# A change to a kernel

A Trainium2 kernel in raw Bass. Each change is traced through the code before it is run; then its result is given, and at the end why.

## The inputs

The reference program's inputs, by name, type and shape:

~~~text
x: float32 [16, 64, 256]
ctx_2048: float32 [16, 64, 256]
L0_xattn_w_in: float32 [192, 64]
L0_xattn_b_in: float32 [192]
L0_xattn_w_out: float32 [64, 64]
L0_xattn_b_out: float32 [64]
L0_xattn_w_ct: float32 [64, 64]
L0_xattn_b_ct: float32 [64]
L0_ffn_gate_w: float32 [8, 256]
L0_ffn_w1: float32 [8, 128, 256]
L0_ffn_w2: float32 [8, 256, 128]
L0_ffn_w3: float32 [8, 128, 256]
L0_ffn_ws1: float32 [128, 256]
L0_ffn_ws2: float32 [256, 128]
L0_ffn_ws3: float32 [128, 256]
~~~

## The kernel

This version passes the check below. Parts that the changes do not touch are left out, as marked.

~~~python
from contextlib import ExitStack
import concourse.bass as bass
from concourse import mybir
F32 = mybir.dt.float32
BF16 = mybir.dt.bfloat16
U32 = mybir.dt.uint32
ALU = mybir.AluOpType
ACT = mybir.ActivationFunctionType
P = 128
B, C, T = 16, 64, 256
PAIRS = B * C // P
HALVES = 4 * PAIRS
H, D = 8, 8
HG = 4
BAND = 64
W = P + BAND
NE, INTER = 8, 128
PARTS = 3
SPAN = PARTS * D
MROW = 96
EPS = 1e-5
NEG = -3.0e38
SLOTS = 5
LOADS = 3
TURNS = 2 * PARTS - 1
LOOP_LO, LOOP_HI = 2, PAIRS - 2
def experts_of(s):
    return [NE] if s == 0 else [2 * s - 2, 2 * s - 1]
class Link:
    def __init__(self, eng, sem):
        self.eng, self.sem, self.base, self.n = eng, sem, 0, 0
    def __call__(self, ins):
        self.n += 1
        ins.then_inc(self.sem, 1)
        return self.n
    def wait(self, n=None, wait_ge=None):
        (wait_ge or type(self.eng).wait_ge)(self.eng, self.sem, self.base + (n or self.n))
    def enter(self, i, per):
        self.start, self.per = self.base + self.n, per
        self.base, self.n = (i - LOOP_LO) * per + self.start, 0
    def leave(self):
        assert self.n == self.per, f"{self.n} links in an iteration"
        self.base, self.n = self.start + (LOOP_HI - LOOP_LO) * self.per, 0
HELD = {mybir.EngineType.SP: "sync", mybir.EngineType.Pool: "pool", mybir.EngineType.DVE: "vector", mybir.EngineType.PE: "tensor",
        mybir.EngineType.Activation: "scalar"}
def build(nc, x, ctx_in, w_qk, b_qk, w_v, b_v, w_o, w_ct, b_ct, w_gate, w_1, w_3, w_2, out):
    with ExitStack() as st:
        def sb(name, shape, dt=F32):
            return st.enter_context(nc.sbuf_tensor(name, shape, dt))
        def ps(name, shape):
            return st.enter_context(nc.psum_tensor(name, shape, F32))
        def sem(name):
            return st.enter_context(nc.semaphore(name))
        s_ps = ps("s_ps", [P, 2, 512])
        st_ps = ps("st_ps", [P, 2, 512])
        h_ps = ps("h_ps", [P, 512])
# ... lines 57 to 59 left out
        q_dram = nc.dram_tensor("q_parts", (2, PARTS, D * H, T), BF16, kind="Internal").ap()
        k_dram = nc.dram_tensor("k_parts", (2, TURNS, D * H, T), BF16, kind="Internal").ap()
# ... lines 62 to 76 left out
        mhalf = sb("mhalf", [P, 1])
        zrows = sb("zrows", [PARTS, HG * T], BF16)
        xin = sb("xin", [P, T])
        xn = sb("xn", [P, T])
        stat1, mv1, ve1, nm1, rs1 = sb("stat1", [P, 6]), sb("mv1", [P, 2]), sb("ve1", [P, 1]), sb("nm1", [P, 1]), sb("rs1", [P, 1])
        parts = sb("parts", [P, 2, TURNS, T], BF16)
        rest = sb("rest", [P, 2, T])
        qs = sb("qs", [P, 4, HG, T], BF16)
        ks = sb("ks", [P, 4, HG, T], BF16)
        masked = sb("masked", [P, 8, W])
        mx = sb("mx", [P, 2, 2 * HG])
        mparts = sb("mparts", [P, 2, PARTS, 2 * HG], BF16)
        mrest = sb("mrest", [P, 2 * HG])
        mt = sb("mt", [PARTS * 2 * HG, 2, P], BF16)
        pt = sb("pt", [P, 2, 2, HG, W])
        v = sb("v", [P, 2, 2, H, 32])
# ... lines 93 to 102 left out
        stat2, mv2, ve2, nm2, rs2 = sb("stat2", [P, 6]), sb("mv2", [P, 2]), sb("ve2", [P, 1]), sb("nm2", [P, 1]), sb("rs2", [P, 1])
        xn2 = sb("xn2", [P, T])
        xn2T = sb("xn2T", [P, 2, P])
        gT = sb("gT", [NE, P])
        gtop, gdif, gexp, gsum, grec = (sb("gtop", [P, 8]), sb("gdif", [P, NE]), sb("gexp", [P, NE]),
                                        sb("gsum", [P, 1]), sb("grec", [P, 1]))
        prob, ptop, pidx, pidf = sb("prob", [P, NE]), sb("ptop", [P, 8]), sb("pidx", [P, 8], U32), sb("pidf", [P, 2])
        pick, comb, combT, crow, cb = (sb("pick", [P, 2, NE]), sb("comb", [P, NE]), sb("combT", [NE, P]),
                                       sb("crow", [1, NE * P]), sb("cb", [P, NE * P]))
        th, u, g = sb("th", [P, 2 * P]), sb("u", [P, 2 * P]), sb("g", [P, 2, 2 * P])
        gwt = sb("gwt", [P, 2, 2, P])
        res = sb("res", [P, T])
        NAMES = """x_in ctx_in w_qk_in w_v_in w_o_in w_ct_in w_gate_in w_ffn_in parts_out row_in crow_in out_done
            consts_ready head_ready mrest_ready mid_ready dup_ready x2k_ready zeros_ready ident_ready ks_ready
            ve1_ready rs1_ready xn_ready v_done vnext_ready v_ready qk_done part1_ready rest_ready part2_ready parts_ready
            s_done max_done mparts_ready mt_done mt_ready st_done exp_done band_done pv_done pv_read
            oT_ready o_done y_ready ct_done x2_ready ve2_ready rs2_ready xn2_ready xt_done xt_ready
            gt_done gt_ready g_done gdif_ready gexp_ready comb_ready combt_done combt_ready cb_ready
            up_done tanh_done hidden_ready gated_ready down_done res_ready dve_link pool_link held_sync held_pool held_vector held_tensor held_scalar""".split()
        S = {n: sem(n) for n in NAMES}
        loaded = [sem(f"loaded{j}") for j in range(4)]
        def hold(eng, sem, value):
            eng.wait_ge(sem, value).then_inc(S["held_" + HELD[eng.engine]], 1)
        def wait(eng, s, r, value, alone=False):
            i, low = r
            if value(low) > 0:
                (hold if alone or eng.engine == mybir.EngineType.SP else type(eng).wait_ge)(eng, S[s] if isinstance(s, str) else s, value(i))
        def run(eng, body, link=None, per=0):
            for i in range(-1, LOOP_LO):
                body((i, i))
            with eng.Fori(LOOP_LO, LOOP_HI) as i:
                if link:
                    link.enter(i, per)
                body((i, LOOP_LO))
                if link:
                    link.leave()
            for i in range(LOOP_HI, PAIRS + 2):
                body((i, i))
        def has_half(k):
            return 0 <= k < HALVES
        def has_pair(p):
            return 0 <= p < PAIRS
        block = st.enter_context(nc.Block())
        @block.sync
        def _(sp):
            sp.dma_start(xin[:, :], x[0:P, :]).then_inc(S["x_in"], 16)
            sp.dma_start(wqk[:, :, :], w_qk).then_inc(S["w_qk_in"], 16)
            sp.dma_start(bqk[:, :], b_qk).then_inc(S["w_qk_in"], 16)
            sp.dma_start(wv[:, :], w_v).then_inc(S["w_v_in"], 16)
            sp.dma_start(bv[:, :, :], b_v.to_broadcast([P, 2 * P])).then_inc(S["w_v_in"], 16)
            sp.dma_start(w1[:, :, :], w_1.rearrange("(c p) e -> p c e", p=P)).then_inc(S["w_ffn_in"], 16)
            def later_weights():
                sp.dma_start(wo[:, :, :], w_o).then_inc(S["w_o_in"], 16)
                sp.dma_start(wct[:, :], w_ct).then_inc(S["w_ct_in"], 16)
                sp.dma_start(bct[:, :], b_ct).then_inc(S["w_ct_in"], 16)
                sp.dma_start(gw[:, :, :], w_gate.rearrange("(c p) e -> p c e", p=P)).then_inc(S["w_gate_in"], 16)
                sp.dma_start(w3[:, :, :], w_3.rearrange("(c p) e -> p c e", p=P)).then_inc(S["w_ffn_in"], 16)
            def stacks(i, low, off):
# ... lines 161 to 163 left out
                wait(sp, "st_done", (i, low), lambda i: 4 * (4 * i + off - 4 + 1))
                wait(sp, "parts_out", pair, lambda p: 16 * 4 * (p + 1))
                if pair[1] == 0:
                    sp.wait_ge(S["zeros_ready"], 2 + slot // 2)
                    sp.wait_ge(S["ks_ready"], 1 + slot // 2)
                for dst, src, turn in ((qs, q_dram, 0), (ks, k_dram, D)):
                    v0 = src[b].rearrange("a (d h) t -> (a d) (h t)", h=H)[0:SPAN, HG * hh * T:HG * (hh + 1) * T]
                    three = bass.AP(tensor=v0.tensor, offset=v0.offset, ap=[[turn * H * T, PARTS], [H * T, SPAN], [1, HG * T]])
                    sp.dma_start(dst[0:PARTS * SPAN, slot, :, :].rearrange("r h t -> r (h t)"), three).then_inc(loaded[slot], 16)
                sp.dma_start(qs[MROW:MROW + PARTS, slot, :, :], zrows[:, :].rearrange("a (h t) -> a h t", h=HG)).then_inc(loaded[slot], 16)
            def body(r):
                i, low = r
                for j in range(4):
                    klow = 4 * low + j
                    if j != 1 and has_half(klow + 3):
                        stacks(i, low, j + 3)
                    if j == 1 and has_pair(low + 2):
                        wait(sp, "xn_ready", r, lambda i: i + 2)
                        sp.dma_start(xin[:, :], x[bass.ds((i + 2) * P, P), :]).then_inc(S["x_in"], 16)
                    if has_half(klow + 1):
                        off = j + 1
                        slot, par = off % 4, off % 2
                        wait(sp, "mt_ready", r, lambda i: 4 * i + off + 1)
                        dst = qs[MROW:MROW + PARTS, slot, :, :].rearrange("a h (q t) -> a (h q) t", q=2)
                        sp.dma_start(dst, mt[:, par, :]).then_inc(S["row_in"], 16)
                    if j == 1 and has_half(klow + 3):
                        stacks(i, low, j + 3)
                    if j == 3 and low == -1:
                        later_weights()
                    if j == 1 and low == 0:
                        sp.dma_start(w2[:, :, :], w_2).then_inc(S["w_ffn_in"], 16)
                    if j == 2 and has_pair(low):
                        wait(sp, "x2_ready", r, lambda i: i)
                        sp.dma_start(ctx[:, :], ctx_in[bass.ds(i * P, P), :]).then_inc(S["ctx_in"], 16)
                        sp.dma_start(xres[:, :], x[bass.ds(i * P, P), :]).then_inc(S["ctx_in"], 16)
                    if j == 0 and has_pair(low + 1):
                        wait(sp, "parts_ready", r, lambda i: i + 2)
                        wait(sp, "dup_ready", r, lambda i: i + 2)
                        wait(sp, loaded[3], r, lambda i: 16 * LOADS * (i + 1))
                        for b in range(2):
                            for t, (dram, n) in enumerate(((q_dram, PARTS), (k_dram, TURNS))):
                                sp.dma_start(dram[b].rearrange("a r t -> r a t"),
                                             parts[C * b:C * b + C, t, 0:n, :]).then_inc(S["parts_out"], 16)
                    if j == 2 and has_pair(low - 2):
                        wait(sp, "res_ready", r, lambda i: i - 1)
                        sp.dma_start(out[bass.ds((i - 2) * P, P), :], res[:, :]).then_inc(S["out_done"], 16)
                    if j == 3 and has_pair(low - 1):
                        wait(sp, "combt_ready", r, lambda i: i)
                        wait(sp, "cb_ready", r, lambda i: i - 1)
                        sp.dma_start(crow[:, :].rearrange("a (e t) -> a e t", e=NE), combT[:, :]).then_inc(S["crow_in"], 16)
# ... lines 214 to 216 left out
        def _(act):
            def exp(r, j, n):
                i, low = r
                kt, g0 = n // 2, 2 * (n % 2)
                wait(act, "st_done", r, lambda i: 4 * (4 * i + j) + n + 1)
                if n == 0:
                    wait(act, "pv_done", r, lambda i: 4 * i + j - 1)
                act.activation(pt[:, j % 2, kt, g0:g0 + 2, :], st_ps[:, n % 2, 0:2 * W].rearrange("p (h w) -> p h w", h=2),
                               ACT.Exp, scale=float(D) ** -0.5).then_inc(S["exp_done"], 1)
            def max_rows(r, j):
                wait(act, "mt_done", r, lambda i: 4 * i + j + 2)
                if has_half(4 * r[1] + j):
                    wait(act, "st_done", r, lambda i: 4 * (4 * i + j) + 2)
                wait(act, "row_in", r, lambda i: 16 * (4 * i + j))
                act.copy(mt[:, (j + 1) % 2, :], st_ps[0:PARTS * 2 * HG, 1, 2 * W:]).then_inc(S["mt_ready"], 1)
            def tanh(r, o, s):
                n = len(experts_of(s)) * P
                wait(act, "up_done", r, lambda i: SLOTS * (i + o) + s + 1)
                wait(act, "hidden_ready", r, lambda i: SLOTS * (i + o) + s)
                act.activation(th[:, 0:n], h_ps[:, 0:n], ACT.Tanh, scale=0.5).then_inc(S["tanh_done"], 1)
            def body(r):
                i, low = r
                mid, tail, new = has_pair(low - 1), has_pair(low - 2), has_pair(low + 1)
                for j in range(4):
                    here = has_half(4 * low + j)
                    if here:
                        exp(r, j, 0)
                    if j == 0 and new:
                        wait(act, "qk_done", r, lambda i: i + 2)
                        wait(act, "parts_out", r, lambda i: 16 * 4 * (i + 1))
                        for t in range(2):
                            act.activation(parts[:, t, 0, :], m_ps[:, T * t:T * t + T], ACT.Identity,
                                           bias=bqk[:, t:t + 1]).then_inc(S["part1_ready"], 1)
                    if has_half(4 * low + j + 1):
                        max_rows(r, j)
                    if here:
                        exp(r, j, 1)
                    if j == 0 and new:
                        wait(act, "rest_ready", r, lambda i: i + 2)
                        act.copy(parts[:, :, 1, :], rest[:, :, :]).then_inc(S["part2_ready"], 1)
                    if j == 0 and has_pair(low):
                        wait(act, "vnext_ready", r, lambda i: i + 1)
                        wait(act, "pv_done", r, lambda i: 4 * i)
                        act.copy(v[:, :, :, :, 0:D].rearrange("p a b h d -> p (a b h) d"),
                                 vnext[:, :, :].rearrange("p a (h d) -> p (a h) d", d=D)).then_inc(S["v_ready"], 1)
                    if j == 0 and tail:
                        tanh(r, -2, 3)
                    if j == 1 and tail:
                        tanh(r, -2, 4)
                    if j == 2 and mid:
                        wait(act, "xt_done", r, lambda i: i)
                        wait(act, "up_done", r, lambda i: SLOTS * (i - 1))
                        act.copy(xn2T[:, :, :].rearrange("p c t -> p (c t)"), m_ps[:, 0:2 * P]).then_inc(S["xt_ready"], 1)
                    if here:
                        exp(r, j, 2)
                    if j == 3 and mid:
                        tanh(r, -1, 2)
                    if j == 2 and mid:
                        wait(act, "gt_done", r, lambda i: i)
                        act.copy(gT[:, :], m_ps[0:NE, 0:P]).then_inc(S["gt_ready"], 1)
                        tanh(r, -1, 0)
                    if here:
                        exp(r, j, 3)
                    if j == 3 and mid:
                        wait(act, "combt_done", r, lambda i: i)
                        wait(act, "crow_in", r, lambda i: 16 * (i - 1))
                        act.copy(combT[:, :], m_ps[0:NE, 0:P]).then_inc(S["combt_ready"], 1)
                    if j == 2 and mid:
                        wait(act, "x2_ready", r, lambda i: i)
                        wait(act, "res_ready", r, lambda i: i - 1)
                        act.copy(x2k[:, :], x2[:, :]).then_inc(S["x2k_ready"], 1)
                        wait(act, "gdif_ready", r, lambda i: i)
                        act.activation(gexp[:, :], gdif[:, :], ACT.Exp, accum_out=gsum[:, :]).then_inc(S["gexp_ready"], 1)
                        tanh(r, -1, 1)
            run(act, body)
        @block.gpsimd
        def _(pool):
            link = Link(pool, S["pool_link"])
            link(pool.memset(mhalf[:, :], -0.5))
            link.wait()
            def zero_keys(half):
                two = slice(2 * half, 2 * half + 2)
                link(pool.memset(ks[:, two, :, :].rearrange("p a b c -> p (a b c)").bitcast(U32), 0))
                return lambda: pool.memset(ks[MROW:MROW + PARTS, two, :, :], -1.0).then_inc(S["ks_ready"], 1)
            def constants():
                link(pool.memset(ident[:, :], 0.0))
# ... lines 303 to 311 left out
                for t in (ident, identb):
                    pool.affine_select(out=t[:, :], in_=t[:, :], compare_op=ALU.not_equal, fill=1.0, base=0,
                                       pattern=[[-1, P]], channel_multiplier=1).then_inc(S["ident_ready"], 1)
            def normalize(r, p, n, src, ve, nm, rs, dst, used):
                wait(pool, f"ve{n}_ready", r, lambda i: i + p + 1)
                pool.tensor_tensor(rs[:, :], ve[:, :], mhalf[:, :], ALU.pow).then_inc(S[f"rs{n}_ready"], 1)
                wait(pool, used, r, lambda i: i + p)
                wait(pool, f"rs{n}_ready", r, lambda i: i + p + 1, alone=True)
                pool.tensor_scalar(dst[:, :], src[:, :], nm[:, 0:1], rs[:, 0:1], ALU.add,
                                   ALU.mult).then_inc(S["xn_ready" if n == 1 else "xn2_ready"], 1)
            def band_cut(r, j, kt):
                wait(pool, "exp_done", r, lambda i: 4 * (4 * i + j) + 2 * kt + 2, alone=True)
                edge = BAND * (1 + kt)
                low_side = pt[:, j % 2, kt, :, 0:edge]
                high_side = pt[:, j % 2, kt, :, edge:W]
                pool.affine_select(out=low_side, in_=low_side, compare_op=ALU.is_ge, fill=0.0,
                                   base=BAND - BAND * kt, pattern=[[0, HG], [1, edge]],
                                   channel_multiplier=-1).then_inc(S["band_done"], 1)
                pool.affine_select(out=high_side, in_=high_side, compare_op=ALU.is_ge, fill=0.0,
                                   base=BAND + BAND * kt - edge, pattern=[[0, HG], [-1, W - edge]],
                                   channel_multiplier=1).then_inc(S["band_done"], 1)
            def spread(r, o):
                wait(pool, "gated_ready", r, lambda i: 4 * (i + o))
                wait(pool, "crow_in", r, lambda i: 16 * (i + o + 1), alone=True)
                pool.partition_broadcast(cb[:, :], crow[:, :], P).then_inc(S["cb_ready"], 1)
            def weigh(r, o, s):
                e0 = experts_of(s)[0]
                if s == 1:
                    wait(pool, "cb_ready", r, lambda i: i + o + 1)
                wait(pool, "hidden_ready", r, lambda i: SLOTS * (i + o) + s + 1)
                wait(pool, "down_done", r, lambda i: SLOTS * (i + o) + s - 1)
                pool.tensor_tensor(gwt[:, s % 2, :, :].rearrange("p e t -> p (e t)"), g[:, s % 2, :],
                                   cb[:, e0 * P:(e0 + 2) * P], ALU.mult).then_inc(S["gated_ready"], 1)
            def body(r):
                i, low = r
                mid, tail = has_pair(low - 1), has_pair(low - 2)
                for j in range(4):
                    here = has_half(4 * low + j)
                    if j == 0 and low == -1:
                        minus = zero_keys(0)
                        normalize(r, 1, 1, xin, ve1, nm1, rs1, xn, "v_done")
                        constants()
                        pool.wait_ge(S["ident_ready"], 2)
                        minus()
                        pool.wait_ge(S["ks_ready"], 1)
                    if j == 0 and tail:
                        weigh(r, -2, 1)
                    if j == 1 and tail:
                        weigh(r, -2, 3)
                    if here:
                        band_cut(r, j, 0)
                    if j == 0 and has_pair(low + 1):
                        wait(pool, "parts_out", r, lambda i: 16 * 4 * (i + 1))
                        wait(pool, "part2_ready", r, lambda i: i + 2)
                        pool.tensor_tensor(parts[:, :, 2, :], rest[:, :, :], parts[:, :, 1, :],
                                           ALU.subtract).then_inc(S["parts_ready"], 1)
                    if j == 0 and low == -1:
                        minus = zero_keys(1)
                        link.wait()
                        minus()
                        pool.wait_ge(S["ks_ready"], 2)
                    if j == 0 and tail:
                        weigh(r, -2, 2)
                    if j == 1 and mid:
                        normalize(r, -1, 2, x2, ve2, nm2, rs2, xn2, "xt_done")
                    if j == 1 and tail:
                        weigh(r, -2, 4)
                    if j == 3 and has_pair(low + 2):
                        normalize(r, 2, 1, xin, ve1, nm1, rs1, xn, "v_done")
                    if here:
                        band_cut(r, j, 1)
                    if j == 3 and mid:
                        spread(r, -1)
            run(pool, body)
        @block.vector
        def _(dve):
            link = Link(dve, S["dve_link"])
            dve.memset(zrows[:, :].bitcast(U32), 0).then_inc(S["zeros_ready"], 1)
            def zero_queries(half):
                two = slice(2 * half, 2 * half + 2)
                dve.memset(qs[:, two, :, :].rearrange("p a b c -> p (a b c)").bitcast(U32), 0).then_inc(S["zeros_ready"], 1)
            def norm_stats(src, stat, mv, ve, nm, ready):
                link(dve.bn_stats(stat[:, :], src[:, :]))
                link.wait(wait_ge=hold)
                link(dve.bn_aggr(mv[:, :], stat[:, :]))
                link.wait()
                dve.tensor_scalar(nm[:, :], mv[:, 0:1], -1.0, None, ALU.mult)
                dve.tensor_scalar(ve[:, :], mv[:, 1:2], EPS, None, ALU.add).then_inc(S[ready], 1)
            def row_max(r, j, n):
                qt = n // 2
                wait(dve, "s_done", r, lambda i: 4 * (4 * i + j + 2) + n + 1, alone=True)
                for hd in range(2):
                    col = 2 * (2 * (n % 2) + hd) + qt
                    ins = dve.tensor_tensor_reduce(masked[:, 2 * n + hd, :], s_ps[:, n % 2, W * hd:W * hd + W], band[:, qt, :], 1.0, NEG,
                                                   ALU.add, ALU.max, mx[:, j % 2, col:col + 1])
                ins.then_inc(S["max_done"], 1)
            def max_head(r, j):
                wait(dve, "mt_done", r, lambda i: 4 * i + j + 1)
                wait(dve, "max_done", r, lambda i: 4 * (4 * i + j + 3))
                dve.tensor_copy(mparts[:, j % 2, 0, :], mx[:, j % 2, :]).then_inc(S["head_ready"], 1)
            def max_part(r, j, step):
                q = j % 2
                if step == 0:
                    wait(dve, "mparts_ready", r, lambda i: 4 * i + j + 2)
                    wait(dve, "head_ready", r, lambda i: 4 * i + j + 3)
                    dve.tensor_tensor(mrest[:, :], mx[:, q, :], mparts[:, q, 0, :], ALU.subtract).then_inc(S["mrest_ready"], 1)
                if step == 1:
                    wait(dve, "mrest_ready", r, lambda i: 4 * i + j + 3)
                    dve.tensor_copy(mparts[:, q, 1, :], mrest[:, :]).then_inc(S["mid_ready"], 1)
                if step == 2:
                    wait(dve, "mid_ready", r, lambda i: 4 * i + j + 3)
                    dve.tensor_tensor(mparts[:, q, 2, :], mrest[:, :], mparts[:, q, 1, :], ALU.subtract).then_inc(S["mparts_ready"], 1)
            def divide_turn(r, b, p):
                wait(dve, "pv_done", r, lambda i: 4 * (i + p) + 2 * b + 2)
                dve.transpose(o1[:, :, :].rearrange("p a b -> p (a b)"), pv_ps[:, :]).then_inc(S["pv_read"], 1)
            def divide_recip(r, b, p):
                wait(dve, "pv_read", r, lambda i: 2 * (i + p) + b + 1)
                link(dve.reciprocal(rden[:, :], o1[:, :, D]))
            def divide(r, b, p):
                link(dve.tensor_tensor(o2[:, :, 0:D], o1[:, :, 0:D], rden[:, :].unsqueeze(2).to_broadcast([P, 16, D]), ALU.mult))
            def divide_back(r, b, p):
                wait(dve, "o_done", r, lambda i: i + p)
                dve.transpose(oT[:, b, :], o2[:, :, :].rearrange("p a b -> p (a b)")).then_inc(S["oT_ready"], 1)
            def hidden(r, o, s):
                n = len(experts_of(s)) * P
                wait(dve, "tanh_done", r, lambda i: SLOTS * (i + o) + s + 1)
                link(dve.scalar_tensor_tensor(out=u[:, 0:n], in0=th[:, 0:n], scalar=1.0, in1=h_ps[:, 0:n],
                                              op0=ALU.add, op1=ALU.mult))
                link.wait()
                if s == 0:
                    wait(dve, "down_done", r, lambda i: SLOTS * (i + o))
                    dst = gwt[:, 0, 0, :]
                else:
                    wait(dve, "gated_ready", r, lambda i: 4 * (i + o) + max(s - 2, 0))
                    dst = g[:, s % 2, 0:n]
                dve.scalar_tensor_tensor(out=dst, in0=u[:, 0:n], scalar=0.5, in1=h_ps[:, 2 * P:2 * P + n],
                                         op0=ALU.mult, op1=ALU.mult).then_inc(S["hidden_ready"], 1)
            def first_rest(r):
                wait(dve, "part1_ready", r, lambda i: 2 * (i + 2))
                wait(dve, "parts_ready", r, lambda i: i + 1)
                for t in range(2):
                    ins = dve.scalar_tensor_tensor(out=rest[:, t, :], in0=m_ps[:, T * t:T * t + T],
                                                   scalar=bqk[:, t:t + 1], in1=parts[:, t, 0, :],
                                                   op0=ALU.add, op1=ALU.subtract)
                ins.then_inc(S["rest_ready"], 1)
            def part_copies(r):
                wait(dve, "part2_ready", r, lambda i: i + 2)
                wait(dve, "parts_out", r, lambda i: 16 * 4 * (i + 1))
                dve.tensor_copy(parts[:, 1, PARTS:TURNS, :], parts[:, 1, 0:TURNS - PARTS, :]).then_inc(S["dup_ready"], 1)
            def next_v(r):
                if r[1] == -1:
                    dve.wait_ge(S["w_v_in"], 32)
                wait(dve, "v_done", r, lambda i: i + 2)
                wait(dve, "v_ready", r, lambda i: i + 1)
                dve.tensor_tensor(vnext[:, :, :].rearrange("p a d -> p (a d)"), m_ps[:, 0:2 * P],
                                  bv[:, :, :].rearrange("p a d -> p (a d)"), ALU.add).then_inc(S["vnext_ready"], 1)
            def gate(r):
                wait(dve, "ctx_in", r, lambda i: 32 * i)
                wait(dve, "ct_done", r, lambda i: i - 1)
                wait(dve, "o_done", r, lambda i: i)
                dve.scalar_tensor_tensor(out=y[:, :], in0=m_ps[:, 0:T], scalar=0.0, in1=ctx[:, :],
                                         op0=ALU.max, op1=ALU.mult).then_inc(S["y_ready"], 1)
            def residual(r):
                if r[1] == 1:
                    dve.wait_ge(S["w_ct_in"], 32)
                wait(dve, "x2k_ready", r, lambda i: i - 1)
                wait(dve, "xn2_ready", r, lambda i: i - 1)
                wait(dve, "ct_done", r, lambda i: i)
                dve.scalar_tensor_tensor(out=x2[:, :], in0=m_ps[:, 0:T], scalar=bct[:, 0:1], in1=xres[:, :],
                                         op0=ALU.add, op1=ALU.add).then_inc(S["x2_ready"], 1)
                wait(dve, "x2_ready", r, lambda i: i)
                norm_stats(x2, stat2, mv2, ve2, nm2, "ve2_ready")
            def result(r):
                wait(dve, "x2k_ready", r, lambda i: i - 1)
                wait(dve, "out_done", r, lambda i: 16 * (i - 2))
                wait(dve, "down_done", r, lambda i: SLOTS * (i - 1))
                dve.tensor_tensor(res[:, :], y_ps[:, 0:T], x2k[:, :], ALU.add).then_inc(S["res_ready"], 1)
            def body(r):
                i, low = r
                mid, tail, new = has_pair(low - 1), has_pair(low - 2), has_pair(low + 1)
                for j in range(4):
                    ahead = has_half(4 * low + j + 2)
                    b, p = {0: (1, -1), 3: (0, 0)}.get(j, (0, -99))
                    ends = has_pair(low + p)
                    if ahead:
                        row_max(r, j, 0)
# ... lines 498 to 505 left out
                        dve.wait_ge(S["w_qk_in"], 32)
                    if j == 0 and ahead:
                        row_max(r, j, 1)
                    if j == 0 and new:
                        first_rest(r)
                    if j == 3 and mid:
                        wait(dve, "gexp_ready", r, lambda i: i)
                        link(dve.reciprocal(grec[:, :], gsum[:, :]))
                        rec_at = link.n
                        hidden(r, -1, 1)
                    if j == 0 and ends:
                        divide_turn(r, b, p)
                    if j == 3 and mid:
                        link.wait(rec_at)
                        link(dve.tensor_scalar(prob[:, :], gexp[:, :], grec[:, 0:1], None, ALU.mult))
                        prob_at = link.n
                    if j != 0 and ahead:
                        row_max(r, j, 1)
                    if j == 3 and mid:
                        link.wait(prob_at, wait_ge=hold)
                        link(dve.max(ptop[:, :], prob[:, :]))
                        top_at = link.n
                    if ends:
# ... lines 529 to 548 left out
                    if j == 3 and mid:
                        link.wait(float_at)
                        for n in range(2):
                            link(dve.tensor_scalar(pick[:, n, :], iota8[:, :], pidf[:, n:n + 1], ptop[:, n:n + 1],
                                                   ALU.is_equal, ALU.mult))
                        pick_at = link.n
                    if ahead:
                        row_max(r, j, 3)
                        max_head(r, j)
                    if j == 3 and mid:
                        link.wait(pick_at)
                        wait(dve, "combt_done", r, lambda i: i - 1)
                        dve.tensor_tensor(comb[:, :], pick[:, 0, :], pick[:, 1, :], ALU.add).then_inc(S["comb_ready"], 1)
                    if ahead:
                        max_part(r, j, 0)
                    if ends:
                        link.wait(divided)
                        divide_back(r, b, p)
                    if ahead:
                        max_part(r, j, 1)
                    if j == 0 and new:
                        part_copies(r)
                    if ahead:
                        max_part(r, j, 2)
                    if j == 0 and tail:
                        hidden(r, -2, 3)
                    if j == 2 and mid:
                        hidden(r, -1, 0)
                    if j == 2 and has_pair(low):
                        divide_turn(r, 0, 0)
                    if j == 2 and has_pair(low + 2):
                        wait(dve, "x_in", r, lambda i: 16 * (i + 3))
                        norm_stats(xin, stat1, mv1, ve1, nm1, "ve1_ready")
                    if j == 0 and low == -1:
                        dve.wait_ge(S["consts_ready"], 2 + NE)
                    if j == 0 and new:
                        next_v(r)
                    if j == 0 and low == -1:
                        zero_queries(1)
                        dve.wait_ge(S["ident_ready"], 2)
                    if j == 1 and mid:
                        residual(r)
                    if j == 1 and tail:
                        hidden(r, -2, 4)
                    if j == 2 and mid:
                        wait(dve, "g_done", r, lambda i: i, alone=True)
                        link(dve.max(gtop[:, :], m_ps[:, 0:NE]))
                        link.wait()
                        dve.tensor_scalar(gdif[:, :], m_ps[:, 0:NE], gtop[:, 0:1], None,
                                          ALU.subtract).then_inc(S["gdif_ready"], 1)
                    if j == 3 and mid:
                        hidden(r, -1, 2)
            run(dve, body, link, DVE_LINKS)
        @block.tensor
        def _(pe):
            def scores(r, j, n):
                slot, qt, g0 = (j + 2) % 4, n // 2, 2 * (n % 2)
                if n == 0:
                    wait(pe, loaded[slot], r, lambda i: 16 * LOADS * (i + (j + 2) // 4 + 1))
                wait(pe, "max_done", r, lambda i: 4 * (4 * i + j + 2) + n - 1)
                for hd in range(2):
                    ins = pe.matmul(s_ps[:, n % 2, W * hd:W * hd + W], qs[:, slot, g0 + hd, P * qt:P * qt + P],
                                    ks[:, slot, g0 + hd, BAND * qt:BAND * qt + W], start=True, stop=True)
                ins.then_inc(S["s_done"], 1)
# ... lines 613 to 623 left out
            def turn_max(r, j):
                wait(pe, "exp_done", r, lambda i: 4 * (4 * i + j))
                wait(pe, "mt_ready", r, lambda i: 4 * i + j + 1)
                if r[1] == -1:
                    pe.wait_ge(S["ident_ready"], 2)
                wait(pe, "mparts_ready", r, lambda i: 4 * i + j + 2)
                pe.matmul(st_ps[0:PARTS * 2 * HG, 1, 2 * W:], mparts[:, (j + 1) % 2, :, :].rearrange("p a b -> p (a b)"), identb[:, :],
                          start=True, stop=True).then_inc(S["mt_done"], 1)
            def probs_v(r, j, kt):
# ... lines 633 to 635 left out
                if kt == 0:
                    wait(pe, "v_ready", r, lambda i: i + (j + 3) // 4)
                    if hh == 0:
                        wait(pe, "pv_read", r, lambda i: (4 * i + j - 1) // 2 if isinstance(i, int) else 2 * i + (j - 1) // 2)
                for gq in range(HG):
                    ins = pe.matmul(pv_ps[32 * gq:32 * gq + 32, T * hh + BAND * kt:T * hh + BAND * kt + W],
                                    v[:, kt, b, HG * hh + gq, :], pt[:, (j - 1) % 2, kt, gq, :],
                                    start=(kt == 0), stop=(kt == 1), skip_group_check=True)
                if kt == 1:
                    ins.then_inc(S["pv_done"], 1)
            def up(r, o, s):
                es = experts_of(s)
                wait(pe, "hidden_ready", r, lambda i: SLOTS * (i + o) + s)
                if s == 0:
                    wait(pe, "xt_ready", r, lambda i: i + o + 1)
                    if r[1] + o == 0:
                        pe.wait_ge(S["w_ffn_in"], 48)
                for t, w in enumerate((w1, w3)):
                    for n, e in enumerate(es):
                        c0 = (2 * t + n) * P
                        for c in range(2):
                            ins = pe.matmul(h_ps[:, c0:c0 + P], w[:, c, e * INTER:(e + 1) * INTER], xn2T[:, c, :],
                                            start=(c == 0), stop=(c == 1))
                ins.then_inc(S["up_done"], 1)
            def down(r, o, s):
                es = experts_of(s)
                if s == 0:
                    wait(pe, "hidden_ready", r, lambda i: SLOTS * (i + o) + 1)
                    wait(pe, "res_ready", r, lambda i: i + o)
                else:
                    wait(pe, "gated_ready", r, lambda i: 4 * (i + o) + s)
                for n, e in enumerate(es):
                    ins = pe.matmul(y_ps[:, 0:T], gwt[:, s % 2, n, :], w2[:, e, :],
                                    start=(s == 0), stop=(s == SLOTS - 1 and n == 1))
                ins.then_inc(S["down_done"], 1)
            def qk(r):
                wait(pe, "combt_ready", r, lambda i: i - 1)
                if r[1] == -1:
                    pe.wait_ge(S["w_qk_in"], 32)
                wait(pe, "xn_ready", r, lambda i: i + 2)
                for t in range(2):
                    ins = pe.matmul(m_ps[:, T * t:T * t + T], wqk[:, t, :], xn[:, :], start=True, stop=True)
                ins.then_inc(S["qk_done"], 1)
            def project_v(r):
                wait(pe, "part1_ready", r, lambda i: 2 * (i + 2))
                wait(pe, "rest_ready", r, lambda i: i + 2)
                if r[1] == -1:
                    pe.wait_ge(S["w_v_in"], 32)
                for kt in range(2):
                    ins = pe.matmul(m_ps[:, P * kt:P * kt + P], xn[:, P * kt:P * kt + P], wv[:, :], start=True, stop=True)
                ins.then_inc(S["v_done"], 1)
            def project_o(r):
                wait(pe, "vnext_ready", r, lambda i: min(i + 2, PAIRS) if isinstance(i, int) else i + 2)
                if r[1] == 1:
                    pe.wait_ge(S["w_o_in"], 16)
                wait(pe, "oT_ready", r, lambda i: 2 * i)
                for b in range(2):
                    for hh in range(2):
                        ins = pe.matmul(m_ps[C * b:C * b + C, 0:T], wo[:, hh, :], oT[:, b, T * hh:T * hh + T],
                                        start=(hh == 0), stop=(hh == 1))
                ins.then_inc(S["o_done"], 1)
            def project_ct(r):
                if r[1] == 1:
                    pe.wait_ge(S["w_ct_in"], 32)
                wait(pe, "y_ready", r, lambda i: i)
                pe.matmul(m_ps[:, 0:T], wct[:, :], y[:, :], start=True, stop=True).then_inc(S["ct_done"], 1)
            def turn_x(r):
                wait(pe, "x2_ready", r, lambda i: i)
                wait(pe, "xn2_ready", r, lambda i: i)
                for c in range(2):
                    ins = pe.transpose(m_ps[:, P * c:P * c + P], xn2[:, P * c:P * c + P], ident[:, :])
                ins.then_inc(S["xt_done"], 1)
            def logits(r):
                if r[1] == 1:
                    pe.wait_ge(S["w_gate_in"], 16)
                wait(pe, "xt_ready", r, lambda i: i)
                for c in range(2):
                    ins = pe.matmul(m_ps[0:NE, 0:P], gw[:, c, :], xn2T[:, c, :], start=(c == 0), stop=(c == 1))
                ins.then_inc(S["gt_done"], 1)
            def turn_logits(r):
                wait(pe, "gt_ready", r, lambda i: i, alone=True)
                pe.transpose(m_ps[:, 0:NE], gT[:, :], ident[0:NE, 0:NE]).then_inc(S["g_done"], 1)
            def turn_comb(r):
                wait(pe, "gdif_ready", r, lambda i: i)
                wait(pe, "comb_ready", r, lambda i: i)
                pe.transpose(m_ps[0:NE, 0:P], comb[:, :], ident[:, :]).then_inc(S["combt_done"], 1)
# ... lines 722 to 726 left out
                    def s(n):
                        if ahead:
                            scores(r, j, n)
                    def t(n):
                        if n == 1 and rows:
                            turn_max(r, j)
                        if here:
                            scores_t(r, j, n)
                    def pv(*kts):
                        if back:
                            for kt in kts:
                                probs_v(r, j, kt)
# ... lines 739 to 799 left out
                        pv(0, 1)
                        s(3)
                        t(2)
                        if mid:
                            up(r, -1, 2)
                        t(3)
                        if mid:
                            turn_comb(r)
            run(pe, body)
DVE_LINKS = 21
_IN = ["x", "ctx_in", "w_qk", "b_qk", "w_v", "b_v", "w_o", "w_ct", "b_ct", "w_gate", "w_1", "w_3", "w_2"]
def kernel(x, ctx_2048, L0_xattn_w_in, L0_xattn_b_in, L0_xattn_w_out, L0_xattn_b_out, L0_xattn_w_ct, L0_xattn_b_ct,
           L0_ffn_gate_w, L0_ffn_w1, L0_ffn_w2, L0_ffn_w3, L0_ffn_ws1, L0_ffn_ws2, L0_ffn_ws3):
    import numpy as np
    import concourse.bacc as bacc
    from concourse.bass_utils import run_bass_kernel_spmd
    a = {k: np.asarray(t) for k, t in locals().items() if k not in ("np", "bacc", "run_bass_kernel_spmd")}
    w_in, b_in = a["L0_xattn_w_in"], a["L0_xattn_b_in"]
    def twice(m):
        z = np.zeros_like(m)
        return np.block([[m, z], [z, m]])
    q_k = w_in[:2 * C].reshape(2, H, D, C).transpose(0, 3, 2, 1).reshape(2, C, C)
    b_qk = b_in[:2 * C].reshape(2, H, D).transpose(2, 1, 0).reshape(C, 2)
    w_o = np.zeros((HG, 32, 2, C), w_in.dtype)
    w_o[:, :D] = a["L0_xattn_w_out"].T.reshape(2, HG, D, C).transpose(1, 2, 0, 3)
    w_o[0, D, 0] = a["L0_xattn_b_out"]
    ins = {
        "x": a["x"].reshape(B * C, T), "ctx_in": a["ctx_2048"].reshape(B * C, T),
        "w_qk": np.stack([twice(q_k[0]), twice(q_k[1])], axis=1), "b_qk": np.concatenate([b_qk, b_qk]),
        "w_v": twice(w_in[2 * C:].T), "b_v": np.tile(b_in[2 * C:], 4).reshape(1, 2 * P),
        "w_o": w_o.reshape(P, 2, C),
        "w_ct": twice(a["L0_xattn_w_ct"]), "b_ct": np.tile(a["L0_xattn_b_ct"], 2).reshape(P, 1),
        "w_gate": a["L0_ffn_gate_w"].T,
        "w_1": np.concatenate([a["L0_ffn_w1"].transpose(2, 0, 1).reshape(T, NE * INTER), a["L0_ffn_ws1"].T], axis=1),
        "w_3": np.concatenate([a["L0_ffn_w3"].transpose(2, 0, 1).reshape(T, NE * INTER), a["L0_ffn_ws3"].T], axis=1),
        "w_2": np.concatenate([a["L0_ffn_w2"].transpose(2, 0, 1), a["L0_ffn_ws2"].T[:, None]], axis=1),
    }
    nc = bacc.Bacc("TRN2", target_bir_lowering=False, num_devices=1)
    arrays, args = {}, []
    for name in _IN:
        t = np.ascontiguousarray(ins[name])
        arrays[f"in_{name}"] = t
        args.append(nc.dram_tensor(f"in_{name}", t.shape, mybir.dt.from_np(t.dtype), kind="ExternalInput").ap())
    args.append(nc.dram_tensor("out_0", (B * C, T), F32, kind="ExternalOutput").ap())
    build(nc, *args)
    r = run_bass_kernel_spmd(nc, [arrays], core_ids=[0])
    return r.results[0]["out_0"].reshape(B, C, T)
~~~

## The check

Each version is built for the chip and then run in the instruction-level simulator with its race detector on. The run must end, and the outputs must be finite and agree with the reference within bounds. A version can fail by a data race, a semaphore race, a deadlock, NaN or inf, wrong values, a read of memory that it has not written, or a refusal by the build. The simulator fills memory that was never written with NaN and refuses most reads of bytes that still belong to an earlier tile.

## Change 1, to the kernel above

~~~diff
--- before.py
+++ after.py
@@ -109,7 +109,10 @@
         prob, ptop, pidx, pidf = sb("prob", [P, NE]), sb("ptop", [P, 8]), sb("pidx", [P, 8], U32), sb("pidf", [P, 2])
         pick, comb, combT, crow, cb = (sb("pick", [P, 2, NE]), sb("comb", [P, NE]), sb("combT", [NE, P]),
                                        sb("crow", [1, NE * P]), sb("cb", [P, NE * P]))
-        th, u, g = sb("th", [P, 2 * P]), sb("u", [P, 2 * P]), sb("g", [P, 2, 2 * P])
+        th = sb("th", [P, 2 * P])
+        u = sb("u", [P, 2, 2 * P])
+        h3 = sb("h3", [P, 2, 2 * P])
+        g = sb("g", [P, 2, 2 * P])
         gwt = sb("gwt", [P, 2, 2, P])
         res = sb("res", [P, T])
         NAMES = """x_in ctx_in w_qk_in w_v_in w_o_in w_ct_in w_gate_in w_ffn_in parts_out row_in crow_in out_done
@@ -118,7 +121,7 @@
             s_done max_done mparts_ready mt_done mt_ready st_done exp_done band_done pv_done pv_read
             oT_ready o_done y_ready ct_done x2_ready ve2_ready rs2_ready xn2_ready xt_done xt_ready
             gt_done gt_ready g_done gdif_ready gexp_ready comb_ready combt_done combt_ready cb_ready
-            up_done tanh_done hidden_ready gated_ready down_done res_ready dve_link pool_link held_sync held_pool held_vector held_tensor held_scalar""".split()
+            up_done tanh_done silu_ready branch_ready hidden_ready gated_ready down_done res_ready dve_link pool_link held_sync held_pool held_vector held_tensor held_scalar""".split()
         S = {n: sem(n) for n in NAMES}
         loaded = [sem(f"loaded{j}") for j in range(4)]
         def hold(eng, sem, value):
@@ -142,6 +145,8 @@
             return 0 <= k < HALVES
         def has_pair(p):
             return 0 <= p < PAIRS
+        def buffer_free(o, s):
+            return lambda i: SLOTS * (i + o) + {0: 0, 1: -1}.get(s, s - 1)
         block = st.enter_context(nc.Block())
         @block.sync
         def _(sp):
@@ -232,8 +237,10 @@
             def tanh(r, o, s):
                 n = len(experts_of(s)) * P
                 wait(act, "up_done", r, lambda i: SLOTS * (i + o) + s + 1)
-                wait(act, "hidden_ready", r, lambda i: SLOTS * (i + o) + s)
+                wait(act, "silu_ready", r, lambda i: SLOTS * (i + o) + s)
                 act.activation(th[:, 0:n], h_ps[:, 0:n], ACT.Tanh, scale=0.5).then_inc(S["tanh_done"], 1)
+                wait(act, "hidden_ready", r, buffer_free(o, s))
+                act.activation(h3[:, s % 2, 0:n], h_ps[:, 2 * P:2 * P + n], ACT.Identity, scale=0.5).then_inc(S["branch_ready"], 1)
             def body(r):
                 i, low = r
                 mid, tail, new = has_pair(low - 1), has_pair(low - 2), has_pair(low + 1)
@@ -254,6 +261,9 @@
                     if j == 0 and new:
                         wait(act, "rest_ready", r, lambda i: i + 2)
                         act.copy(parts[:, :, 1, :], rest[:, :, :]).then_inc(S["part2_ready"], 1)
+                    if j == 0 and new:
+                        wait(act, "part2_ready", r, lambda i: i + 2)
+                        act.copy(parts[:, 1, PARTS:TURNS, :], parts[:, 1, 0:TURNS - PARTS, :]).then_inc(S["dup_ready"], 1)
                     if j == 0 and has_pair(low):
                         wait(act, "vnext_ready", r, lambda i: i + 1)
                         wait(act, "pv_done", r, lambda i: 4 * i)
@@ -334,6 +344,17 @@
                 wait(pool, "gated_ready", r, lambda i: 4 * (i + o))
                 wait(pool, "crow_in", r, lambda i: 16 * (i + o + 1), alone=True)
                 pool.partition_broadcast(cb[:, :], crow[:, :], P).then_inc(S["cb_ready"], 1)
+            def hidden(r, o, s):
+                n = len(experts_of(s)) * P
+                wait(pool, "silu_ready", r, lambda i: SLOTS * (i + o) + s + 1)
+                wait(pool, "branch_ready", r, lambda i: SLOTS * (i + o) + s + 1)
+                if s == 0:
+                    wait(pool, "down_done", r, lambda i: SLOTS * (i + o))
+                    dst = gwt[:, 0, 0, :]
+                else:
+                    wait(pool, "gated_ready", r, lambda i: 4 * (i + o) + max(s - 2, 0))
+                    dst = g[:, s % 2, :]
+                pool.tensor_tensor(dst, u[:, s % 2, 0:n], h3[:, s % 2, 0:n], ALU.mult).then_inc(S["hidden_ready"], 1)
             def weigh(r, o, s):
                 e0 = experts_of(s)[0]
                 if s == 1:
@@ -357,7 +378,10 @@
                     if j == 0 and tail:
                         weigh(r, -2, 1)
                     if j == 1 and tail:
+                        hidden(r, -2, 3)
                         weigh(r, -2, 3)
+                    if j == 3 and mid:
+                        hidden(r, -1, 1)
                     if here:
                         band_cut(r, j, 0)
                     if j == 0 and has_pair(low + 1):
@@ -375,8 +399,13 @@
                     if j == 1 and mid:
                         normalize(r, -1, 2, x2, ve2, nm2, rs2, xn2, "xt_done")
                     if j == 1 and tail:
+                        hidden(r, -2, 4)
                         weigh(r, -2, 4)
-                    if j == 3 and has_pair(low + 2):
+                    if j == 2 and mid:
+                        hidden(r, -1, 0)
+                    if j == 3 and mid:
+                        hidden(r, -1, 2)
+                    if j == 2 and has_pair(low + 2):
                         normalize(r, 2, 1, xin, ve1, nm1, rs1, xn, "v_done")
                     if here:
                         band_cut(r, j, 1)
@@ -432,20 +461,12 @@
             def divide_back(r, b, p):
                 wait(dve, "o_done", r, lambda i: i + p)
                 dve.transpose(oT[:, b, :], o2[:, :, :].rearrange("p a b -> p (a b)")).then_inc(S["oT_ready"], 1)
-            def hidden(r, o, s):
+            def silu(r, o, s):
                 n = len(experts_of(s)) * P
-                wait(dve, "tanh_done", r, lambda i: SLOTS * (i + o) + s + 1)
-                link(dve.scalar_tensor_tensor(out=u[:, 0:n], in0=th[:, 0:n], scalar=1.0, in1=h_ps[:, 0:n],
-                                              op0=ALU.add, op1=ALU.mult))
-                link.wait()
-                if s == 0:
-                    wait(dve, "down_done", r, lambda i: SLOTS * (i + o))
-                    dst = gwt[:, 0, 0, :]
-                else:
-                    wait(dve, "gated_ready", r, lambda i: 4 * (i + o) + max(s - 2, 0))
-                    dst = g[:, s % 2, 0:n]
-                dve.scalar_tensor_tensor(out=dst, in0=u[:, 0:n], scalar=0.5, in1=h_ps[:, 2 * P:2 * P + n],
-                                         op0=ALU.mult, op1=ALU.mult).then_inc(S["hidden_ready"], 1)
+                wait(dve, "branch_ready", r, lambda i: SLOTS * (i + o) + s + 1)
+                wait(dve, "hidden_ready", r, buffer_free(o, s))
+                dve.scalar_tensor_tensor(out=u[:, s % 2, 0:n], in0=th[:, 0:n], scalar=1.0, in1=h_ps[:, 0:n],
+                                         op0=ALU.add, op1=ALU.mult).then_inc(S["silu_ready"], 1)
             def first_rest(r):
                 wait(dve, "part1_ready", r, lambda i: 2 * (i + 2))
                 wait(dve, "parts_ready", r, lambda i: i + 1)
@@ -454,10 +475,6 @@
                                                    scalar=bqk[:, t:t + 1], in1=parts[:, t, 0, :],
                                                    op0=ALU.add, op1=ALU.subtract)
                 ins.then_inc(S["rest_ready"], 1)
-            def part_copies(r):
-                wait(dve, "part2_ready", r, lambda i: i + 2)
-                wait(dve, "parts_out", r, lambda i: 16 * 4 * (i + 1))
-                dve.tensor_copy(parts[:, 1, PARTS:TURNS, :], parts[:, 1, 0:TURNS - PARTS, :]).then_inc(S["dup_ready"], 1)
             def next_v(r):
                 if r[1] == -1:
                     dve.wait_ge(S["w_v_in"], 32)
@@ -512,7 +529,7 @@
                         wait(dve, "gexp_ready", r, lambda i: i)
                         link(dve.reciprocal(grec[:, :], gsum[:, :]))
                         rec_at = link.n
-                        hidden(r, -1, 1)
+                        silu(r, -1, 1)
                     if j == 0 and ends:
                         divide_turn(r, b, p)
                     if j == 3 and mid:
@@ -566,14 +583,12 @@
                         divide_back(r, b, p)
                     if ahead:
                         max_part(r, j, 1)
-                    if j == 0 and new:
-                        part_copies(r)
                     if ahead:
                         max_part(r, j, 2)
                     if j == 0 and tail:
-                        hidden(r, -2, 3)
+                        silu(r, -2, 3)
                     if j == 2 and mid:
-                        hidden(r, -1, 0)
+                        silu(r, -1, 0)
                     if j == 2 and has_pair(low):
                         divide_turn(r, 0, 0)
                     if j == 2 and has_pair(low + 2):
@@ -589,7 +604,7 @@
                     if j == 1 and mid:
                         residual(r)
                     if j == 1 and tail:
-                        hidden(r, -2, 4)
+                        silu(r, -2, 4)
                     if j == 2 and mid:
                         wait(dve, "g_done", r, lambda i: i, alone=True)
                         link(dve.max(gtop[:, :], m_ps[:, 0:NE]))
@@ -597,7 +612,7 @@
                         dve.tensor_scalar(gdif[:, :], m_ps[:, 0:NE], gtop[:, 0:1], None,
                                           ALU.subtract).then_inc(S["gdif_ready"], 1)
                     if j == 3 and mid:
-                        hidden(r, -1, 2)
+                        silu(r, -1, 2)
             run(dve, body, link, DVE_LINKS)
         @block.tensor
         def _(pe):
@@ -645,7 +660,8 @@
                     ins.then_inc(S["pv_done"], 1)
             def up(r, o, s):
                 es = experts_of(s)
-                wait(pe, "hidden_ready", r, lambda i: SLOTS * (i + o) + s)
+                wait(pe, "silu_ready", r, lambda i: SLOTS * (i + o) + s)
+                wait(pe, "branch_ready", r, lambda i: SLOTS * (i + o) + s)
                 if s == 0:
                     wait(pe, "xt_ready", r, lambda i: i + o + 1)
                     if r[1] + o == 0:
@@ -806,7 +822,7 @@
                         if mid:
                             turn_comb(r)
             run(pe, body)
-DVE_LINKS = 21
+DVE_LINKS = 16
 _IN = ["x", "ctx_in", "w_qk", "b_qk", "w_v", "b_v", "w_o", "w_ct", "b_ct", "w_gate", "w_1", "w_3", "w_2"]
 def kernel(x, ctx_2048, L0_xattn_w_in, L0_xattn_b_in, L0_xattn_w_out, L0_xattn_b_out, L0_xattn_w_ct, L0_xattn_b_ct,
            L0_ffn_gate_w, L0_ffn_w1, L0_ffn_w2, L0_ffn_w3, L0_ffn_ws1, L0_ffn_ws2, L0_ffn_ws3):
~~~

### Trace

1. The hunks in order.
 - `u` becomes `[P, 2, 2 * P]`, and `h3` of that shape is new. Both are SBUF, +3 KiB per partition.
 - Semaphores `silu_ready` and `branch_ready` are new, and helper `buffer_free` is added.
 - ACT `tanh`: waits on `silu_ready`, then a second activation copies 0.5 × `h_ps[:, 2P:]` to `h3`.
 - ACT takes over the copy into `parts[:, 1, 3:5]`, incrementing `dup_ready`.
 - Pool gains `hidden` (`u*h3` into `g` or `gwt`) at five places, and `normalize(r, 2, 1, ...)` moves from j=3 to j=2.
 - DVE `hidden` becomes `silu`, and `part_copies` is gone.
 - PE `up` waits on `silu_ready` and `branch_ready`. `DVE_LINKS` goes from 21 to 16.

2. Left out in part: body, constants, probs_v, scores_t, stacks. The PE places of `up` and `down` are mostly unseen, but the diff does not move them.

3. Link count. The old `hidden` made one link per call and ran five times per iteration: slot 3 at j=0, 4 at j=1, 0 at j=2, 1 and 2 at j=3. `silu` makes none, and 21 − 5 = 16, so `leave` holds. `rec_at = link.n` precedes `silu(r, -1, 1)`, and `link.wait(rec_at)` still guards `grec`.

4. `buffer_free`: is the half of `u` or `h3` free? Slots alternate 1,0,1,0 for s=1..4, and s=0 uses half 0.
 - s=0: last user is slot 4 of the pair before, count 5(i+o).
 - s=1: slot 3 before, count 5(i+o)−1.
 - s=2, 3, 4: slots 0, 1, 2, counts +1, +2, +3.
 The dict gives 0, −1, 1, 2, 3, which matches. At low=1, o=−1, s=1 the value is −1, so no wait is emitted, and none is needed. At i=2, o=−1, s=1 it is 4: slots 0 to 3 of pair 0. In the last body, i=9, o=−2, s=4 gives 5·7+3 = 38: pairs 0 to 6 (35) plus slots 0 to 2.

5. PSUM bank of `h_ps`: can ACT and DVE read it at once? All of `h_ps` is one 2 KiB bank, and the Trainium skill's PSUM page says two engines in one bank and quadrant collide, reads included. `silu` waits `branch_ready` at 5(i+o)+s+1, after ACT's second read. The next `tanh` waits `silu_ready` at +s and `up_done` at +s+1. `up` waits both `silu_ready` and `branch_ready` at +s, so PE writes after all three reads. No overlap remains.

6. Does `branch_ready` also cover `th`, now that nothing waits on `tanh_done`? Tanh is issued just before the branch copy on ACT. The PSUM page calls the ScalarE queue strict FIFO, and a completion increment on the later instruction follows the earlier one. `row_max` relies on the same form, with one increment after two writes of `mx`. The `th` write is therefore ordered; the overwrite of `th` waits `silu_ready`.

7. Pool `hidden` operands. `u`, `h3`, `g` and `gwt` are all SBUF, so Pool touches no PSUM. For s=0, n=128 against `gwt[:, 0, 0, :]`; for s≥1, n=256 against `g[:, s % 2, :]`. Value: (tanh+1)·h1 · 0.5·h3, the old product.

8. Reuse of `g` and `gwt`. `hidden` waits `gated_ready` 4(i+o)+max(s−2,0): for s=3 that is 1 (weigh of slot 1, same half), for s=4 it is 2. For s=1 and 2 all weighs of the pair before are done. For s=0 `down_done` 5(i+o) covers slot 4, the last user of `gwt[0]`. `weigh` waits `hidden_ready` s+1, which puts a semaphore between the two Pool instructions.

9. Counter order. Pool issues slots 3, 4, 0, 1, 2 per body, DVE `silu` the same, ACT `tanh` 3, 4, 0, 1, 2. Each semaphore has one incrementing engine, so counts name the intended slot.

10. Deadlock question, j=0 and j=1. ACT `tanh(-2,3)` needs `hidden_ready` +2, hidden of slot 1, which Pool issued at j=3 of the body before. Pool at j=1 starts with `hidden(-2,3)`, needing `silu` 3 at the end of DVE j=0. The weigh behind it waited for that result before too. `hidden(-2,4)` follows `normalize(-1,2)`, which needs `ve2_ready` i from `residual`; DVE issues `residual` before `silu(-2,4)`. No cycle.

11. Deadlock question, j=2. Pool runs `band_cut(2,0)`, `hidden(-1,0)`, `normalize`, `band_cut(2,1)`. `hidden(-1,0)` needs `tanh(-1,0)`, which ACT issues after exp(2,2), and `silu` at the end of DVE j=2. The moved `normalize` needs `ve1_ready` i+3. DVE reaches it after `divide_turn(r, 0, 0)`, which waits `pv_done` 4i+2. That is half 4i+1, whose band cuts Pool finished at j=1. `v_done` i+2 is already awaited by `next_v` at DVE j=0. `band_cut(2,1)` feeds only the `pv` of half 4i+2, printed at j=3. This closes.

12. Deadlock question, j=3. `hidden(-1,1)` needs `silu` 1, behind `row_max(3,0)` and `gexp_ready` (ACT end of j=2). `hidden(-1,2)` needs `silu` 2 at the end of DVE j=3, behind `row_max(3,3)`. That needs PE `s(3)` after `pv(0, 1)` of half 4i+2, cut at j=2. ACT `tanh(-1,2)` needs `hidden_ready` +1, from Pool j=2. Nothing there needs `band_cut(3,0)` or `band_cut(3,1)`; those feed the next body.

13. Moved `normalize`, memory. `xn` is overwritten after `v_done` i+2, issued behind `qk` of the same pair. `nm1` and `ve1` are rewritten only after `x_in` 16(i+3), whose DMA waits `xn_ready` i+2. In body −1: `x_in` 32, `ve1_ready` 2, `v_done` 1, all consistent.

14. `dup_ready` on ACT. The old `parts_out` wait is gone, but ACT passes 16·4·(i+1) earlier at j=0. `part2_ready` i+2 covers part 1, and `rest_ready`, awaited before it, implies part 0 landed. Rows 3:5 are written, 0:2 read, without overlap. Pool writes row 2. SP still waits `dup_ready` i+2 before the DMA. At i=−1 that is 1.

15. Weighing. Two semaphores and 3 KiB are small growth. Identity with a scale and no bias has the same form as the Tanh call. The riskiest new access is DVE `silu` reading the `h_ps` bank while ACT copies its other half; `wait(dve, "branch_ready", r, lambda i: SLOTS * (i + o) + s + 1)` closes it. The remaining risk is a cycle through unseen PE placement. The forecast is a pass.

Verdict before the run: it passes the check (chance of passing: 86 in 100).

### Result

The version passed the check.

## Why change 1 passed

A near version failed with a data race:

~~~text
PsumBankConflict: PSUM bank conflict (core 0): DVE READ(h_ps) and the earlier Activation READ(h_ps) both use PSUM bank 4, partitions 0-31, and nothing orders them: the earlier instruction is Activation instruction #53 and engine DVE is only synchronized with Activation instructions through #52.
Prior Instruction I-472 : ACT Activation out=[dt.float32@h3_set:[[512, 128], [1, 128]]] in=[dt.float32@h_ps_set+256:[[512, 128], [1, 128]], 0, 0.5, 0] func=ActivationFunctionType.Identity  update:S[branch_ready]++1
[cut]
~~~

From that version to this one:

~~~diff
--- before.py
+++ after.py
@@ -464,5 +464,5 @@
             def silu(r, o, s):
                 n = len(experts_of(s)) * P
-                wait(dve, "tanh_done", r, lambda i: SLOTS * (i + o) + s + 1)
+                wait(dve, "branch_ready", r, lambda i: SLOTS * (i + o) + s + 1)
                 wait(dve, "hidden_ready", r, buffer_free(o, s))
                 dve.scalar_tensor_tensor(out=u[:, s % 2, 0:n], in0=th[:, 0:n], scalar=1.0, in1=h_ps[:, 0:n],
~~~

The weak spot is PSUM tensor `h_ps`. ACT `tanh` now reads it twice: the Tanh of `h_ps[:, 0:n]`, then the Identity copy of `h_ps[:, 2 * P:2 * P + n]` into `h3`. DVE `silu` reads `h_ps[:, 0:n]` as `in1`. The columns differ but the bank is the same. The PSUM page gives the rule: no two engines may access one bank and quadrant at once, reads against reads included. The message applies it.

In the near version `silu` waited on `tanh_done`, which the first ACT read increments. The second could still be running. The message names that pair: the earlier Activation instruction #53, reading `h_ps_set+256` with scale 0.5 and updating `branch_ready`, while DVE was synchronized only through #52, likely the Tanh.

The line `wait(dve, "branch_ready", r, lambda i: SLOTS * (i + o) + s + 1)` moves the wait to the later instruction's increment. ScalarE is strict FIFO by the PSUM page, so the Tanh's write of `th` is covered too. On the other side, the next Tanh waits `silu_ready`, and `up` waits both `silu_ready` and `branch_ready` before PE rewrites the bank. Behaviour on a chip: not run.

The trace in hindsight. The forecast was right. Step 5 decided it: it asked whether ACT and DVE could read the one bank together and closed that with `branch_ready` at 5(i+o)+s+1; step 15 named that DVE read as the riskiest new access and that same wait as what closes it, and the near version's failure confirms it. Step 6 rightly added that the later ACT increment also covers `th`.

The recounted values hold: 21 − 5 = 16 links, 38 for the last `buffer_free`, 3 KiB of growth.

Steps 10 to 12 rested partly on PE placements in left-out lines, as steps 2 and 15 admit. The pass settles in the simulator that no cycle arises there and that the moved `normalize` is ordered.

To carry over. When a second read of a PSUM bank is added behind an existing one on an engine, check that the other engine's wait covers the last read, not only the first, even where the columns differ and both accesses are reads.
